# A change to a kernel

A Trainium2 kernel in raw Bass. Each change is traced through the code before it is run; then its result is given, and at the end why.

## The inputs

From the reference program:

~~~python
kernel_name = 'mk_early_fusion_d1_tok_img1024_r4_2035fe'
~~~

The reference program's inputs, by name, type and shape:

~~~text
x: float32 [8, 3, 256, 256]
txt: float32 [8, 77, 256]
L0_tok_scharr: float32 [2, 1, 3, 3]
L0_attn_ln_g: float32 [256]
L0_attn_ln_b: float32 [256]
L0_attn_mix_w: float32 [256, 1, 3]
L0_attn_mix_b: float32 [256]
L0_attn_Wi: float32 [256, 256]
L0_attn_bi: float32 [256]
L0_attn_Wsin: float32 [256, 64]
L0_attn_bsin: float32 [64]
L0_attn_Wd: float32 [256, 64]
L0_attn_bd: float32 [64]
L0_attn_Wsel: float32 [256, 64]
L0_attn_bsel: float32 [64]
L0_attn_Wso: float32 [64, 256]
L0_attn_bso: float32 [256]
L0_attn_Wg: float32 [256, 256]
L0_attn_bg: float32 [256]
L0_attn_Wout: float32 [256, 256]
L0_attn_bout: float32 [256]
L0_ffn_k0: bool [512, 1024]
L0_ffn_k1: bool [1024, 1024]
L0_ffn_k2: bool [1024, 256]
L0_ffn_s0: float32 []
L0_ffn_s1: float32 []
L0_ffn_s2: float32 []
~~~

## The kernel

This version passes the check below. Parts that the changes do not touch are left out, as marked.

~~~python
from contextlib import ExitStack
import concourse.bass as bass
from concourse import mybir
ALU = mybir.AluOpType
ACT = mybir.ActivationFunctionType
F32 = mybir.dt.float32
F16 = mybir.dt.float16
U8 = mybir.dt.uint8
P = 128
GRAY = (0.2989, 0.587, 0.114)
EPS = 1e-5
class Signal:
    def __init__(self, sem, per_batch, unit=1, start=0):
        self.sem, self.per_batch, self.unit, self.start = sem, per_batch, unit, start
    def at(self, batch, k):
# ... lines 16 to 27 stand in the diff
    NT = 3
    TW = TXT + 1
    NPAIR = NH // 2
    assert H == 2 * P and D == 2 * P and SD == P // 2 and TXT < P and S <= 512 and B % 2 == 0
    H2_SCALE = 0.125
    with ExitStack() as ctx:
        def sb(name, shape, dt=F32):
            return ctx.enter_context(nc.sbuf_tensor(name, shape, dt))
        def sem(name):
# ... lines 37 to 61 stand in the diff
        k1_raw = sb("k1_raw", [P, NH, HID], U8)
        k2_raw = sb("k2_raw", [P, NH, D], U8)
# ... lines 64 to 70 stand in the diff
        s_all = sb("s_all", [P, 2])
        img = sb("img", [P, 2, C, 2, D])
        gray_a = sb("gray_a", [P, 2, D])
        gray_b = sb("gray_b", [P, 2, D])
        gray = sb("gray", [P, 4, D + 2])
        edge = [sb(f"edge{c}", [P, 2, D]) for c in range(2)]
        edge_abs = [sb(f"edge_abs{c}", [P, 2, D]) for c in range(2)]
        h0 = sb("h0", [P, NT, D])
# ... lines 79 to 81 left out
        sq1 = sb("sq1", [P, NT])
        mean1 = sb("mean1", [P, NT])
        dvar1 = sb("dvar1", [P, NT])
# ... lines 85 to 91 stand in the diff
        mid = sb("mid", [P, NF, S])
        mixa = sb("mixa", [P, NF, S])
        mixT = sb("mixT", [P, NF, S])
        xs = sb("xs", [SD, S])
        dec = sb("dec", [SD, S])
        sel = sb("sel", [SD, S])
        nx = sb("nx", [SD, S])
# ... lines 99 to 105 left out
        h1 = sb("h1", [P, 2, NT, D])
# ... lines 107 to 109 left out
        sq2 = sb("sq2", [P, NT])
        mean2 = sb("mean2", [P, NT])
# ... lines 112 to 117 stand in the diff
        x2l = sb("x2l", [P, NF, SW], F16)
        r0h = sb("r0h", [P, NH, SW], F16)
        r0l = sb("r0l", [P, NH, SW], F16)
        r1h = sb("r1h", [P, NH, SW], F16)
        r1l = sb("r1l", [P, NH, SW], F16)
        outb = sb("outb", [P, NT, D])
# ... lines 124 to 146 stand in the diff
        x2h_ok = sig("x2h_ok", 1)
# ... lines 148 to 163 stand in the diff
        fin = sig("fin", 2, start=1)
        pow1 = sig("pow1", 1)
        pow2 = sig("pow2", 1)
        pe_t1 = sig("pe_t1", NF)
        pe_sd = sig("pe_sd", 2)
        pe_u = sig("pe_u", NF)
# ... lines 170 to 173 left out
        pe_f1 = sig("pe_f1", NPAIR)
        pe_f2 = sig("pe_f2", NPAIR)
        pe_f3 = sig("pe_f3", 2)
        def wait(eng, signal, batch, k):
            eng.wait_ge(signal.sem, signal.at(batch, k))
# ... lines 179 to 186 stand in the diff
            def load_image(n, par):
                if not (isinstance(n, int) and n < 2):
# ... lines 189 to 256 stand in the diff
                nc.gpsimd.tensor_tensor(rs1[:].rearrange("p a t -> p (a t)"), var1[:].rearrange("p a t -> p (a t)"),
                                        neg_half[:], ALU.pow).then_inc(pow1.sem, 1)
            def rsqrt2(n):
                wait(pool, ln2, n, NT + 6)
                nc.gpsimd.tensor_tensor(rs2[:], var2[:], neg_half[:, 0:NT], ALU.pow).then_inc(pow2.sem, 1)
# ... lines 262 to 264 left out
            with pool.Fori(0, B - 3, 2) as b0:
# ... lines 266 to 268 left out
            rsqrt2(B - 1)
        @block.scalar
        def _(act):
            act_fn = nc.scalar.activation
# ... lines 273 to 286 stand in the diff
                    act_fn(hT[:, f, 1:1 + H].rearrange("q (p j) -> q j p", j=2),
                           A[:, f, 0:H].rearrange("q (j p) -> q j p", j=2), ACT.Identity,
# ... lines 289 to 304 stand in the diff
                    act_fn(uT[:, f], A[:, f, 0:S], ACT.Tanh, bias=col_bi[:, f:f + 1]).then_inc(u_ok.sem, 1)
            def gate_g(n):
                for f in range(NF):
                    wait(act, pe_g, n, f + 1)
                    act_fn(gT[:, f], Bk[:, f, 0:S], ACT.Sigmoid, bias=col_bg[:, f:f + 1]).then_inc(g_ok.sem, 1)
            def x2_high(n):
                wait(act, pe_t2, n, 1)
                act_fn(x2h[:, :, 0:S], A[:, :, 0:S], ACT.Copy).then_inc(x2h_ok.sem, 1)
            def hidden_high(n, par, q, produced, dst, done):
                wait(act, produced, n, q + 1)
                act_fn(dst[:, 2 * q:2 * q + 2, 0:S], Q[(q + par) % 2][:, :, 0:S], ACT.Relu).then_inc(done.sem, 1)
            def h0_high(n, par, q):
                hidden_high(n, par, q, pe_f1, r0h, r0h_ok)
# ... lines 318 to 365 stand in the diff
            def gray_rest(n, par):
                wait(dve, gray_red, n, 1)
                V.scalar_tensor_tensor(gray_b[:], img[:, par, 1], GRAY[1], gray_a[:], ALU.mult, ALU.add).then_inc(gray_sum.sem, 1)
                wait(dve, gray_sum, n, 1)
                V.scalar_tensor_tensor(gray[:, 1:3, 1:D + 1], img[:, par, 2], GRAY[2], gray_b[:], ALU.mult, ALU.add).then_inc(gray_sum.sem, 1)
            order = [(1, 1), (1, 2), (0, 0), (0, 1), (0, 2), (2, 0), (2, 1), (2, 2)]
            def edges(n, first, last):
                for k in range(first, last):
                    c, (dy, dx) = k % 2, order[k // 2]
                    if k < 2:
                        wait(dve, edge_init, n, k + 1)
                    else:
                        wait(dve, edge_acc, n, k - 1)
                    if k == 4:
                        wait(dve, shifted, n, 4)
# ... lines 381 to 386 stand in the diff
            def moments(n, done, st, total, dif, sq, mean, dvar):
                wait(dve, done, n, NT)
                V.tensor_tensor(total[:], st[:, :, 1:3], st[:, :, 4:6], ALU.add).then_inc(done.sem, 1)
                V.tensor_tensor(dif[:], st[:, :, 1], st[:, :, 4], ALU.subtract).then_inc(done.sem, 1)
                wait(dve, done, n, NT + 2)
                V.tensor_tensor(sq[:], dif[:], dif[:], ALU.mult).then_inc(done.sem, 1)
                V.tensor_scalar(mean[:], total[:, :, 0], 0.5, None, ALU.mult).then_inc(done.sem, 1)
                wait(dve, done, n, NT + 3)
                V.scalar_tensor_tensor(dvar[:], sq[:], D / 4, total[:, :, 1], ALU.mult, ALU.add).then_inc(done.sem, 1)
                wait(dve, done, n, NT + 5)
            def norm1_stats(n):
                wait(dve, ld_txt, n, 1)
                wait(dve, tok_ok, n, 1)
                for t in range(NT):
                    V.bn_stats(st1[:, t], h0[:, t]).then_inc(ln1.sem, 1)
# ... lines 402 to 425 stand in the diff
                wait(dve, gates, n, 2)
                V.scalar_tensor_tensor(nx[:], dec[:], 1.0, xs[:], ALU.subtract, ALU.mult).then_inc(state.sem, 1)
                wait(dve, state, n, 1)
                V.tensor_tensor_scan(states[:], dec[:], nx[:], 0.0, ALU.mult, ALU.subtract).then_inc(state.sem, 1)
                wait(dve, gates, n, 3)
                wait(dve, state, n, 2)
                V.tensor_tensor(selst[:], states[:], sel[:], ALU.mult).then_inc(state.sem, 1)
            def blend(n):
                for f in range(NF):
                    wait(dve, pe_so, n, f + 1)
                    wait(dve, u_ok, n, f + 1)
                    V.scalar_tensor_tensor(yu[:, f], A[:, f, 0:S], col_bso[:, f:f + 1], uT[:, f],
                                           ALU.add, ALU.subtract).then_inc(yz.sem, 1)
                wait(dve, yz, n, NF)
                wait(dve, g_ok, n, NF)
                V.tensor_tensor(gyu[:], gT[:], yu[:], ALU.mult).then_inc(yz.sem, 1)
# ... lines 442 to 455 stand in the diff
                    wait(dve, h1_ok, n, t + 1)
# ... lines 457 to 467 stand in the diff
            def hidden_low(n, par, q, high_ok, high, dst, done):
                wait(dve, high_ok, n, q + 1)
                V.scalar_tensor_tensor(dst[:, 2 * q:2 * q + 2, 0:S], Q[(q + par) % 2][:, :, 0:S], 0.0,
                                       high[:, 2 * q:2 * q + 2, 0:S], ALU.max, ALU.subtract).then_inc(done.sem, 1)
            def h0_low(n, par, q):
                hidden_low(n, par, q, r0h_ok, r0h, r0l, r0l_ok)
            def h1_low(n, par, q):
                hidden_low(n, par, q, r1h_ok, r1h, r1l, r1l_ok)
            def finish(n, par):
                wait_before(dve, st_out, n)
                wait(dve, pe_f3, n, 1)
                V.scalar_tensor_tensor(outb[:, 0:2].rearrange("p t w -> p (t w)"), Q[par][:, 0, 0:2 * D],
                                       s_all[:, 1:2], h1[:, par, 0:2].rearrange("p t w -> p (t w)"),
                                       ALU.mult, ALU.add).then_inc(fin.sem, 1)
                wait(dve, pe_f3, n, 2)
                V.scalar_tensor_tensor(outb[0:TXT, 2], Q[par][0:TXT, 1, 0:D], s_all[0:TXT, 1:2],
# ... lines 484 to 560 stand in the diff
            step(B - 2, 0, tokens=False)
            step(B - 1, 1, mixer=False, tokens=False)
        @block.tensor
        def _(pe):
            mm = nc.tensor.matmul
            def transposes(bank, f, src):
                for t in range(NT):
                    rows = P if t < 2 else TW
# ... lines 569 to 574 stand in the diff
                        wait(pe, norm_ok, n, NT)
                    transposes(A, f, norm).then_inc(pe_t1.sem, 1)
            def project(dst, w, lo, width):
                for k in range(NF):
                    last = mm(dst, w[:, k, lo:lo + width], mixT[:, k], start=(k == 0), stop=(k == NF - 1))
                return last
# ... lines 581 to 588 left out
            def g_inputs(n):
                wait(pe, gates, n, 3)
                for f in range(NF):
                    project(Bk[:, f, 0:S], w_g, f * P, P).then_inc(pe_g.sem, 1)
# ... lines 593 to 597 left out
            def mixer_output(n):
                wait(pe, yz, n, NF + 2)
                for t in range(NT):
                    rows = P if t < 2 else TXT
                    for k in range(NF):
                        lhs = zT[:, k, t:H:2] if t < 2 else zT[:, k, H:S]
                        last = mm(Bk[0:rows, t // 2, (t % 2) * D:(t % 2 + 1) * D], lhs, w_out[:, k],
# ... lines 605 to 607 left out
            def transpose_norm2(n):
                wait(pe, norm2_ok, n, NT)
                for f in range(NF):
                    last = transposes(A, f, norm2)
                last.then_inc(pe_t2.sem, 1)
            def both(dst, lhs, k, high, low, first, last):
                mm(dst, lhs, high[:, k, 0:S], start=first, stop=False)
                return mm(dst, lhs, low[:, k, 0:S], start=False, stop=last)
# ... lines 616 to 626 stand in the diff
                                    k == 0, k == NF - 1)
                last.then_inc(pe_f1.sem, 1)
            def layer2(n, par, q):
                if q == 0:
                    wait(pe, r0l_ok, n, NPAIR - 1)
                if q >= 2:
                    wait(pe, r1l_ok, n, q - 1)
                for ks in (range(0, NH - 2), range(NH - 2, NH)):
# ... lines 635 to 638 left out
                    for m in range(2):
                        col = (2 * q + m) * P
                        for k in ks:
                            last = both(Q[(q + par) % 2][:, m, 0:S], w1[:, k, col:col + P], k, r0h, r0l,
                                        k == 0, k == NH - 1)
                last.then_inc(pe_f2.sem, 1)
            def layer3(n, par, ks):
                for t in range(NT):
                    rows = P if t < 2 else TXT
                    dst = Q[par][0:rows, t // 2, (t % 2) * D:(t % 2 + 1) * D]
                    for k in ks:
                        for part, r1 in enumerate((r1h, r1l)):
                            last = mm(dst, r1[:, k, t * P:t * P + rows], w2[:, k],
                                      start=(k == 0 and part == 0 and t != 1), stop=(k == NH - 1 and part == 1),
                                      skip_group_check=True)
                    if t > 0 and ks[-1] == NH - 1:
# ... lines 655 to 666 stand in the diff
                    u_inputs(n)
                    g_inputs(n)
                layer2(b, par, 1)
                if mixer:
# ... lines 671 to 675 left out
                wait(pe, r1l_ok, b, NPAIR - 1)
                layer3(b, par, range(0, NH - 2))
                if mixer:
                    transpose_norm2(n)
# ... lines 680 to 716 stand in the diff
    r = _run(nc, [arrays], core_ids=[0])
    return r.results[0]["out_0_dram"]
~~~

## The check

Each version is built for the chip and then run in the instruction-level simulator with its race detector on. The run must end, and the outputs must be finite and agree with the reference within bounds. A version can fail by a data race, a semaphore race, a deadlock, NaN or inf, wrong values, a read of memory that it has not written, or a refusal by the build. The simulator fills memory that was never written with NaN and refuses most reads of bytes that still belong to an earlier tile. The race detector takes semaphore waits and drains, with what follows from them, as order. Queue order serves between TensorE's matmuls and transposes, except in the row-tile case below; on another engine it does not order a compute instruction's write after an earlier compute instruction's read, whatever the distance. It also counts as data races, when nothing orders them, two engines on one PSUM bank and 32-partition quadrant, reads included; two matmuls from different row tiles of one tiling mode into one bank and quadrant; and two Pool instructions in which different Q7 cores both read or both write the same 16 partitions, the cores being counted from each operand's start partition. A wait on an engine's compute instruction covers its earlier compute instructions. Most reads of SBUF or PSUM bytes last written under another tensor's name are refused, padding included.

## Change 1, to the kernel above

~~~diff
--- before.py
+++ after.py
@@ -16,12 +16,21 @@
         return batch * (self.per_batch * self.unit) + (k * self.unit + self.start)
     def all_before(self, batch):
         return self.at(batch, 0)
-def early_fusion_kernel(nc, x, txt, scharr, ln_g, ln_b, mix_w, mix_b, Wi, bi, Wsin, bsin, Wd, bd,
-                        Wsel, bsel, Wso, bso, Wg, bg, Wout, bout, k0, k1, k2, s0, s1, s2, out):
+ROW_PARTS = (("scharr", 18), ("s", 3), ("bout", 256))
+COL_PARTS = (("ln_g", 2), ("ln_b", 2), ("mix_w", 6), ("mix_b", 2), ("bi", 2), ("bg", 2), ("bso", 2),
+             ("bsin_bd", 1), ("bsel", 1))
+W_PARTS = (("Wsin_Wd", 128), ("Wsel", 64), ("Wi", 256), ("Wg", 256))
+def spans(parts):
+    at, found = 0, {}
+    for name, width in parts:
+        found[name] = (at, at + width)
+        at += width
+    return found, at
+def early_fusion_kernel(nc, x, txt, row_pack, col_pack, w_pack, Wso, Wout, k0, k1, k2, out):
     B, C, H, D = x.shape
     TXT = txt.shape[1]
     S = H + TXT
-    SD = Wsin.shape[1]
+    SD = Wso.shape[0]
     HID = k0.shape[1]
     NF = D // P
     NH = HID // P
@@ -37,25 +46,31 @@
             return ctx.enter_context(nc.semaphore(name))
         def sig(name, per_batch, unit=1, start=0):
             return Signal(sem(name), per_batch, unit, start)
-        ident = sb("ident", [P, P])
+        identw = sb("identw", [P, P + 2])
+        ident = identw[:, 1:P + 1]
+        tap_diag = sb("tap_diag", [P, 3, 3, P])
+        tap_up = sb("tap_up", [P, 3, P])
+        tap_down = sb("tap_down", [P, 3, P])
         neg_half = sb("neg_half", [P, 2 * NT])
+        row_at, row_width = spans(ROW_PARTS)
+        col_at, col_width = spans(COL_PARTS)
+        w_at, w_width = spans(W_PARTS)
+        rows_all = sb("rows_all", [P, row_width])
+        cols = sb("cols", [P, col_width])
+        w_in = sb("w_in", [P, NF, w_width])
+        def col(name):
+            return cols[:, slice(*col_at[name])]
+        taps_in = rows_all[:, slice(*row_at["scharr"])]
+        s_in = rows_all[:, slice(*row_at["s"])]
+        row_bout = rows_all[:, slice(*row_at["bout"])]
+        col_g, col_b, col_mixb, col_bi, col_bg, col_bso = (
+            col(name) for name in ("ln_g", "ln_b", "mix_b", "bi", "bg", "bso"))
+        col_mixw = col("mix_w").rearrange("p (f t) -> p f t", t=3)
+        col_bsin = col("bsin_bd")[0:SD]
+        col_bd = col("bsin_bd")[SD:P]
+        col_bsel = col("bsel")[0:SD]
+        w_sd, w_sel, w_i, w_g = (w_in[:, :, slice(*w_at[name])] for name in ("Wsin_Wd", "Wsel", "Wi", "Wg"))
         taps = sb("taps", [P, 18])
-        taps_in = sb("taps_in", [P, 18])
-        col_g = sb("col_g", [P, NF])
-        col_b = sb("col_b", [P, NF])
-        col_mixw = sb("col_mixw", [P, NF, 3])
-        col_mixb = sb("col_mixb", [P, NF])
-        col_bi = sb("col_bi", [P, NF])
-        col_bg = sb("col_bg", [P, NF])
-        col_bso = sb("col_bso", [P, NF])
-        col_bsin = sb("col_bsin", [SD, 1])
-        col_bd = sb("col_bd", [P, 1])
-        col_bsel = sb("col_bsel", [SD, 1])
-        row_bout = sb("row_bout", [P, D])
-        w_i = sb("w_i", [P, NF, D])
-        w_g = sb("w_g", [P, NF, D])
-        w_sd = sb("w_sd", [P, NF, P])
-        w_sel = sb("w_sel", [P, NF, SD])
         w_so = sb("w_so", [SD, D])
         w_out = sb("w_out", [P, NF, D])
         k0_raw = sb("k0_raw", [P, 2 * NF, HID], U8)
@@ -64,7 +79,6 @@
         w0 = sb("w0", [P, NF, HID], F16)
         w1 = sb("w1", [P, NH, HID], F16)
         w2 = sb("w2", [P, NH, D], F16)
-        s_in = sb("s_in", [P, 3])
         sgn = sb("sgn", [P, 3])
         w1_aff = sb("w1_aff", [P, 2])
         s_mag = sb("s_mag", [P, 3])
@@ -85,7 +99,7 @@
         var1 = sb("var1", [P, 2, NT])
         rs1 = sb("rs1", [P, 2, NT])
         rs1p = sb("rs1p", [P, NT])
-        nmr = sb("nmr", [P, NT])
+        nmr = sb("nmr", [P, 2, NT])
         norm = sb("norm", [P, NT, D])
         res = sb("res", [P, NT, D])
         hT = sb("hT", [P, NF, S + 2])
@@ -112,6 +126,7 @@
         dvar2 = sb("dvar2", [P, NT])
         var2 = sb("var2", [P, NT])
         rs2 = sb("rs2", [P, NT])
+        nmr2 = sb("nmr2", [P, NT])
         norm2 = sb("norm2", [P, NT, D])
         SW = S + 1
         x2h = sb("x2h", [P, NF, SW], F16)
@@ -124,23 +139,32 @@
         A = ctx.enter_context(nc.psum_tensor("psA", [P, 2, 512], F32))
         Bk = ctx.enter_context(nc.psum_tensor("psB", [P, 2, 512], F32))
         Q = [ctx.enter_context(nc.psum_tensor(f"psQ{i}", [P, 2, 512], F32)) for i in range(2)]
-        ld_small = sem("ld_small")
-        ld_mixw = sem("ld_mixw")
+        ld_row = sem("ld_row")
+        ld_col = sem("ld_col")
+        ld_win = sem("ld_win")
+        ld_wout = sem("ld_wout")
         ld_k = [sem(f"ld_k{i}") for i in range(3)]
         cleared = sem("cleared")
         ident_set = sem("ident_set")
         prep = sem("prep")
         w0_part = sem("w0_part")
+        tap_base = sem("tap_base")
+        tap_mats = sem("tap_mats")
+        first_init = sem("first_init")
+        first_acc = sem("first_acc")
+        first_conv = sem("first_conv")
         w_ready = [sem(f"w_ready{i}") for i in range(3)]
         ld_img = sig("ld_img", 1, 16)
         ld_txt = sig("ld_txt", 1, 16)
         shifted = sig("shifted", 4, 16)
         st_out = sig("st_out", 2, 16, start=16)
         gray_red = sig("gray_red", 1)
-        edge_init = sig("edge_init", 2)
+        edge_init = sig("edge_init", 2, start=-4)
         edge_abs_ok = sig("edge_abs_ok", 2)
         hT_ok = sig("hT_ok", 2 * NF)
         mid_ok = sig("mid_ok", NF)
+        norm_ok = sig("norm_ok", NT)
+        norm2_ok = sig("norm2_ok", NT)
         gates = sig("gates", 3)
         u_ok = sig("u_ok", NF)
         g_ok = sig("g_ok", NF)
@@ -148,16 +172,15 @@
         r0h_ok = sig("r0h_ok", NPAIR)
         r1h_ok = sig("r1h_ok", NPAIR)
         gray_sum = sig("gray_sum", 2)
-        edge_acc = sig("edge_acc", 16)
+        edge_acc = sig("edge_acc", 16, start=-32)
         tok_ok = sig("tok_ok", 1)
         ln1 = sig("ln1", NT + 9)
-        norm_ok = sig("norm_ok", 2 * NT)
+        res_ok = sig("res_ok", NT)
         mix = sig("mix", 2 * NF)
         state = sig("state", 3)
         yz = sig("yz", NF + 2)
         h1_ok = sig("h1_ok", NT)
-        ln2 = sig("ln2", NT + 6)
-        norm2_ok = sig("norm2_ok", NT)
+        ln2 = sig("ln2", NT + 7)
         x2l_ok = sig("x2l_ok", 1)
         r0l_ok = sig("r0l_ok", NPAIR)
         r1l_ok = sig("r1l_ok", NPAIR)
@@ -179,8 +202,6 @@
         def wait_before(eng, signal, batch):
             if not (isinstance(batch, int) and batch < 1):
                 eng.wait_ge(signal.sem, signal.all_before(batch))
-        N_SMALL = 15
-        N_MIXW = 7
         block = ctx.enter_context(nc.Block())
         @block.sync
         def _(sp):
@@ -189,68 +210,47 @@
                     wait(sp, gray_sum, n - 2, 2)
                 sp.dma_start(img[:, par], x[n].rearrange("c (p j) w -> p c j w", j=2)).then_inc(ld_img.sem, 16)
             def load_text(n):
+                wait_before(sp, res_ok, n)
                 wait_before(sp, norm_ok, n)
                 sp.dma_start(h0[0:TXT, 2], txt[n]).then_inc(ld_txt.sem, 16)
             def shift_rows(n):
                 wait(sp, gray_sum, n, 2)
                 lo, hi = 112, P - 1
                 sp.dma_start(gray[1:1 + lo, 0, 1:D + 1], gray[0:lo, 2, 1:D + 1]).then_inc(shifted.sem, 16)
+                sp.dma_start(gray[1 + lo:1 + hi, 0, 1:D + 1], gray[lo:hi, 2, 1:D + 1]).then_inc(shifted.sem, 16)
                 sp.dma_start(gray[0:lo, 3, 1:D + 1], gray[1:1 + lo, 1, 1:D + 1]).then_inc(shifted.sem, 16)
-                sp.dma_start(gray[1 + lo:1 + hi, 0, 1:D + 1], gray[lo:hi, 2, 1:D + 1]).then_inc(shifted.sem, 16)
                 sp.dma_start(gray[lo:hi, 3, 1:D + 1], gray[1 + lo:1 + hi, 1, 1:D + 1]).then_inc(shifted.sem, 16)
-            def store(n):
-                wait(sp, fin, n, 1)
-                sp.dma_start(out[n, 0:H].rearrange("(p j) w -> p j w", j=2), outb[:, 0:2]).then_inc(st_out.sem, 16)
-                wait(sp, fin, n, 2)
-                sp.dma_start(out[n, H:S], outb[0:TXT, 2]).then_inc(st_out.sem, 16)
-            sp.sem_inc(st_out.sem, st_out.start)
+            sp.dma_start(rows_all[:], row_pack.partition_broadcast(P)).then_inc(ld_row, 16)
             load_image(0, 0)
-            sp.dma_start(taps_in[:], scharr.rearrange("a b c d -> (a b c d)").partition_broadcast(P)).then_inc(ld_small, 16)
-            sp.dma_start(row_bout[:], bout.partition_broadcast(P)).then_inc(ld_small, 16)
-            for i, s in enumerate((s0, s1, s2)):
-                sp.dma_start(s_in[:, i:i + 1], s.partition_broadcast(P)).then_inc(ld_small, 16)
-            sp.wait_ge(cleared, 2)
+            sp.dma_start(cols[:], col_pack).then_inc(ld_col, 16)
+            sp.wait_ge(cleared, 1)
             load_text(0)
-            for dst, src in ((col_g, ln_g), (col_b, ln_b), (col_mixb, mix_b), (col_bi, bi), (col_bg, bg), (col_bso, bso)):
-                sp.dma_start(dst[:], src.rearrange("(f p) -> p f", p=P), allow_slow_non_contiguous=True).then_inc(ld_small, 16)
-            sp.dma_start(col_mixw[:], mix_w.rearrange("(f p) a t -> p f (a t)", p=P)).then_inc(ld_small, 16)
-            for dst, src in ((col_bsin[:], bsin), (col_bd[SD:P], bd), (col_bsel[:], bsel)):
-                sp.dma_start(dst, src.rearrange("(p a) -> p a", a=1)).then_inc(ld_small, 16)
-            sp.dma_start(w_sd[:, :, 0:SD], Wsin.rearrange("(f p) n -> p f n", p=P)).then_inc(ld_mixw, 16)
-            sp.dma_start(w_sd[:, :, SD:P], Wd.rearrange("(f p) n -> p f n", p=P)).then_inc(ld_mixw, 16)
-            sp.dma_start(w_sel[:], Wsel.rearrange("(f p) n -> p f n", p=P)).then_inc(ld_mixw, 16)
-            sp.dma_start(w_i[:], Wi.rearrange("(f p) n -> p f n", p=P)).then_inc(ld_mixw, 16)
-            sp.dma_start(w_g[:], Wg.rearrange("(f p) n -> p f n", p=P)).then_inc(ld_mixw, 16)
+            load_image(1, 1)
+            sp.dma_start(w_in[:], w_pack.rearrange("(f p) n -> p f n", p=P)).then_inc(ld_win, 16)
             shift_rows(0)
-            load_image(1, 1)
-            sp.dma_start(w_so[:], Wso).then_inc(ld_mixw, 16)
-            sp.dma_start(w_out[:], Wout.rearrange("(f p) n -> p f n", p=P)).then_inc(ld_mixw, 16)
-            sp.dma_start(k0_raw[:], k0.rearrange("(f p) n -> p f n", p=P)).then_inc(ld_k[0], 16)
-            sp.dma_start(k1_raw[:], k1.rearrange("(f p) n -> p f n", p=P)).then_inc(ld_k[1], 16)
-            sp.dma_start(k2_raw[:], k2.rearrange("(f p) n -> p f n", p=P)).then_inc(ld_k[2], 16)
+            sp.dma_start(w_so[:], Wso).then_inc(ld_wout, 16)
+            sp.dma_start(w_out[:], Wout.rearrange("(f p) n -> p f n", p=P)).then_inc(ld_wout, 16)
+            for i, (raw, k) in enumerate(((k0_raw, k0), (k1_raw, k1), (k2_raw, k2))):
+                sp.dma_start(raw[:], k.rearrange("(f p) n -> p f n", p=P)).then_inc(ld_k[i], 16)
+            shift_rows(1)
             load_text(1)
-            shift_rows(1)
             with sp.Fori(0, B - 3, 2) as b0:
                 for par in range(2):
                     b = b0 + par
                     load_image(b + 2, par)
                     load_text(b + 2)
                     shift_rows(b + 2)
-                    store(b)
-            store(B - 2)
-            store(B - 1)
-            sp.wait_ge(st_out.sem, st_out.at(B - 1, 2))
         @block.gpsimd
         def _(pool):
+            nc.gpsimd.memset(h0[:, 2], 0.0).then_inc(cleared, 1)
+            nc.gpsimd.memset(identw[:], 0.0).then_inc(ident_set, 1)
+            pool.wait_ge(ident_set, 1)
+            nc.gpsimd.affine_select(out=identw[:], in_=identw[:], compare_op=ALU.not_equal, fill=1.0, base=1,
+                                    pattern=[[-1, P + 2]], channel_multiplier=1).then_inc(ident_set, 1)
             nc.gpsimd.memset(gray[:], 0.0).then_inc(cleared, 1)
-            nc.gpsimd.memset(h0[:, 2], 0.0).then_inc(cleared, 1)
             nc.gpsimd.memset(neg_half[:], -0.5).then_inc(cleared, 1)
             nc.gpsimd.memset(hT[:], 0.0).then_inc(cleared, 1)
             nc.gpsimd.memset(h1[:, :, 2], 0.0).then_inc(cleared, 1)
-            nc.gpsimd.memset(ident[:], 0.0).then_inc(ident_set, 1)
-            pool.wait_ge(ident_set, 1)
-            nc.gpsimd.affine_select(out=ident[:], in_=ident[:], compare_op=ALU.not_equal, fill=1.0, base=0,
-                                    pattern=[[-1, P]], channel_multiplier=1).then_inc(ident_set, 1)
             pool.wait_ge(cleared, 5)
             def rsqrt1(n):
                 wait(pool, ln1, n, NT + 7)
@@ -273,14 +273,33 @@
             def gray_first(n, par):
                 wait(act, ld_img, n, 1)
                 act_fn(gray_a[:], img[:, par, 0], ACT.Copy, scale=GRAY[0]).then_inc(gray_red.sem, 1)
-            def edge_first(n):
+            def edge_first(n, c, done):
                 wait(act, gray_sum, n, 2)
-                for c in range(2):
-                    act_fn(edge[c][:], gray[:, 1:3, 0:D], ACT.Copy, scale=taps[:, 9 * c + 3:9 * c + 4]).then_inc(edge_init.sem, 1)
+                act_fn(edge[c][:], gray[:, 1:3, 0:D], ACT.Copy, scale=taps[:, 9 * c + 3:9 * c + 4]).then_inc(done, 1)
             def edge_fold(n):
                 for c in range(2):
                     wait(act, edge_acc, n, 15 + c)
                     act_fn(edge_abs[c][:], edge[c][:], ACT.Abs).then_inc(edge_abs_ok.sem, 1)
+            def edge_fold_first(n):
+                act.wait_ge(first_conv, n + 1)
+                act_fn(edge_abs[0][:].rearrange("p a b -> p (a b)"), Q[n][:, 0], ACT.Abs).then_inc(edge_abs_ok.sem, 1)
+                act.wait_ge(first_acc, 8 * (n + 1))
+                act_fn(edge_abs[1][:], edge[1][:], ACT.Abs).then_inc(edge_abs_ok.sem, 1)
+            def normalize(n):
+                wait(act, ln1, n, NT + 8)
+                for t in range(NT):
+                    act_fn(norm[:, t], h0[:, t], ACT.Identity, scale=rs1[:, 1, t:t + 1],
+                           bias=nmr[:, 1, t:t + 1]).then_inc(norm_ok.sem, 1)
+            def normalize2(n, par):
+                wait(act, ln2, n, NT + 7)
+                for t in range(NT):
+                    act_fn(norm2[:, t], h1[:, par, t], ACT.Identity, scale=rs2[:, t:t + 1],
+                           bias=nmr2[:, t:t + 1]).then_inc(norm2_ok.sem, 1)
+            def store(n):
+                wait(act, fin, n, 1)
+                act.dma_start(out[n, 0:H].rearrange("(p j) w -> p j w", j=2), outb[:, 0:2]).then_inc(st_out.sem, 16)
+                wait(act, fin, n, 2)
+                act.dma_start(out[n, H:S], outb[0:TXT, 2]).then_inc(st_out.sem, 16)
             def to_feature_major(n):
                 for f in range(NF):
                     wait(act, pe_t1, n, f + 1)
@@ -289,16 +308,15 @@
                            scale=col_g[:, f:f + 1], bias=col_b[:, f:f + 1]).then_inc(hT_ok.sem, 1)
                     act_fn(hT[:, f, 1 + H:1 + S], A[:, f, H:S], ACT.Identity,
                            scale=col_g[:, f:f + 1], bias=col_b[:, f:f + 1]).then_inc(hT_ok.sem, 1)
-                for f in range(NF):
                     wait(act, hT_ok, n, 2 * f + 2)
                     act_fn(mid[:, f], hT[:, f, 1:1 + S], ACT.Identity,
                            scale=col_mixw[:, f, 1:2], bias=col_mixb[:, f:f + 1]).then_inc(mid_ok.sem, 1)
             def gate_state(n):
                 wait(act, pe_sd, n, 1)
-                act_fn(dec[:], Bk[SD:P, 0, 0:S], ACT.Sigmoid, bias=col_bd[SD:P]).then_inc(gates.sem, 1)
-                act_fn(xs[:], Bk[0:SD, 0, 0:S], ACT.Tanh, bias=col_bsin[:]).then_inc(gates.sem, 1)
+                act_fn(dec[:], Bk[SD:P, 0, 0:S], ACT.Sigmoid, bias=col_bd).then_inc(gates.sem, 1)
+                act_fn(xs[:], Bk[0:SD, 0, 0:S], ACT.Tanh, bias=col_bsin).then_inc(gates.sem, 1)
                 wait(act, pe_sd, n, 2)
-                act_fn(sel[:], Bk[0:SD, 1, 0:S], ACT.Sigmoid, bias=col_bsel[:]).then_inc(gates.sem, 1)
+                act_fn(sel[:], Bk[0:SD, 1, 0:S], ACT.Sigmoid, bias=col_bsel).then_inc(gates.sem, 1)
             def gate_u(n):
                 for f in range(NF):
                     wait(act, pe_u, n, f + 1)
@@ -318,48 +336,69 @@
             def h1_high(n, par, q):
                 hidden_high(n, par, q, pe_f2, r1h, r1h_ok)
             def step(b, par, mixer=True, tokens=True):
-                n, t = b + 1, b + 2
-                for q in range(NPAIR):
-                    h0_high(b, par, q)
+                n, t, other = b + 1, b + 2, 1 - par
+                h0_high(b, par, 0)
+                if tokens:
+                    gray_first(t, par)
+                h0_high(b, par, 1)
+                h0_high(b, par, 2)
+                if tokens:
+                    edge_first(t, 0, edge_init.sem)
+                h0_high(b, par, 3)
                 if mixer:
                     to_feature_major(n)
                 if tokens:
-                    gray_first(t, par)
-                    edge_first(t)
+                    edge_first(t, 1, edge_init.sem)
                 h1_high(b, par, 0)
                 if mixer:
                     gate_state(n)
                     gate_u(n)
                     gate_g(n)
                 h1_high(b, par, 1)
+                if tokens:
+                    edge_fold(t)
                 h1_high(b, par, 2)
                 if tokens:
-                    edge_fold(t)
+                    normalize(t)
                 h1_high(b, par, 3)
                 if mixer:
+                    normalize2(n, other)
                     x2_high(n)
+                store(b)
+            def w1_convert(k):
+                act_fn(w1[:, k], k1_raw[:, k], ACT.Identity, scale=w1_aff[:, 0:1], bias=w1_aff[:, 1:2]).then_inc(w_ready[1], 1)
+            act.wait_ge(prep, 1)
+            act.wait_ge(ident_set, 2)
+            for dy in range(3):
+                for dx in range(3):
+                    act_fn(tap_diag[:, dy, dx], ident, ACT.Copy,
+                           scale=taps[:, 3 * dy + dx:3 * dy + dx + 1]).then_inc(tap_base, 1)
             gray_first(0, 0)
-            act.wait_ge(prep, 1)
-            edge_first(0)
-            edge_fold(0)
-            act.wait_ge(ld_small, 16 * N_SMALL)
+            edge_first(0, 1, first_init)
+            gray_first(1, 1)
+            edge_fold_first(0)
+            normalize(0)
+            act.wait_ge(ld_col, 16)
             act.wait_ge(cleared, 5)
             to_feature_major(0)
-            gray_first(1, 1)
-            edge_first(1)
+            edge_first(1, 1, first_init)
             gate_state(0)
+            gate_g(0)
             gate_u(0)
-            gate_g(0)
-            edge_fold(1)
+            edge_fold_first(1)
             act.wait_ge(prep, 5)
             act.wait_ge(ld_k[1], 16)
-            act_fn(w1[:], k1_raw[:], ACT.Identity, scale=w1_aff[:, 0:1], bias=w1_aff[:, 1:2]).then_inc(w_ready[1], 1)
+            for k in range(NH // 2):
+                w1_convert(k)
+            normalize2(0, 0)
             x2_high(0)
+            normalize(1)
             with act.Fori(0, B - 3, 2) as b0:
                 for par in range(2):
                     step(b0 + par, par)
             step(B - 2, 0, tokens=False)
             step(B - 1, 1, mixer=False, tokens=False)
+            act.wait_ge(st_out.sem, st_out.at(B - 1, 2))
         @block.vector
         def _(dve):
             V = nc.vector
@@ -381,6 +420,18 @@
                     tap = 9 * c + 3 * dy + dx
                     V.scalar_tensor_tensor(edge[c][:], gray[:, dy:dy + 2, dx:dx + D], taps[:, tap:tap + 1], edge[c][:],
                                            ALU.mult, ALU.add).then_inc(edge_acc.sem, 1)
+            def edges_first(n, first, last):
+                for k in range(first, last):
+                    if k == 0:
+                        dve.wait_ge(first_init, n + 1)
+                    else:
+                        dve.wait_ge(first_acc, 8 * n + k)
+                    if k == 2:
+                        wait(dve, shifted, n, 4)
+                    dy, dx = order[k]
+                    tap = 9 + 3 * dy + dx
+                    V.scalar_tensor_tensor(edge[1][:], gray[:, dy:dy + 2, dx:dx + D], taps[:, tap:tap + 1], edge[1][:],
+                                           ALU.mult, ALU.add).then_inc(first_acc, 1)
             def tokens_done(n):
                 wait(dve, edge_abs_ok, n, 2)
                 V.tensor_tensor(h0[:, 0:2], edge_abs[0][:], edge_abs[1][:], ALU.add).then_inc(tok_ok.sem, 1)
@@ -402,24 +453,22 @@
                 moments(n, ln1, st1, sum1, dif1, sq1, mean1, dvar1)
                 V.tensor_scalar(var1[:, 0], dvar1[:], 1.0 / D, EPS, ALU.mult, ALU.add).then_inc(ln1.sem, 1)
                 V.tensor_scalar(var1[:, 1], dvar1[:], (1.0 + EPS) / D, EPS * EPS, ALU.mult, ALU.add).then_inc(ln1.sem, 1)
-            def norm1_apply(n):
+            def norm1_bias(n):
                 wait(dve, pow1, n, 1)
+                V.scalar_tensor_tensor(nmr[:], mean1[:].unsqueeze(1).to_broadcast([P, 2, NT]), -1.0, rs1[:],
+                                       ALU.mult, ALU.mult).then_inc(ln1.sem, 1)
                 V.tensor_scalar(rs1p[:], rs1[:, 0], 1.0, None, ALU.add).then_inc(ln1.sem, 1)
+            def norm1_residual(n):
+                wait(dve, ln1, n, NT + 9)
                 for t in range(NT):
-                    V.tensor_scalar(norm[:, t], h0[:, t], mean1[:, t:t + 1], rs1[:, 1, t:t + 1],
-                                    ALU.subtract, ALU.mult).then_inc(norm_ok.sem, 1)
-                wait(dve, ln1, n, NT + 8)
-                V.scalar_tensor_tensor(nmr[:], mean1[:], -1.0, rs1[:, 0], ALU.mult, ALU.mult).then_inc(ln1.sem, 1)
-                for t in range(NT):
-                    V.scalar_tensor_tensor(res[:, t], h0[:, t], rs1p[:, t:t + 1], row_bout[:],
-                                           ALU.mult, ALU.add).then_inc(norm_ok.sem, 1)
+                    V.scalar_tensor_tensor(res[:, t], h0[:, t], rs1p[:, t:t + 1], row_bout,
+                                           ALU.mult, ALU.add).then_inc(res_ok.sem, 1)
             def mix_tokens(n):
                 for f in range(NF):
                     wait(dve, mid_ok, n, f + 1)
                     V.scalar_tensor_tensor(mixa[:, f], hT[:, f, 0:S], col_mixw[:, f, 0:1], mid[:, f],
                                            ALU.mult, ALU.add).then_inc(mix.sem, 1)
-                for f in range(NF):
-                    wait(dve, mix, n, f + 1)
+                    wait(dve, mix, n, 2 * f + 1)
                     V.scalar_tensor_tensor(mixT[:, f], hT[:, f, 2:S + 2], col_mixw[:, f, 2:3], mixa[:, f],
                                            ALU.mult, ALU.add).then_inc(mix.sem, 1)
             def scan_states(n):
@@ -442,14 +491,13 @@
                 wait(dve, yz, n, NF + 1)
                 V.tensor_tensor(zT[:], gyu[:], uT[:], ALU.add).then_inc(yz.sem, 1)
             def residual(n, par):
-                wait(dve, ln1, n, NT + 9)
-                wait(dve, norm_ok, n, 2 * NT)
+                wait(dve, res_ok, n, NT)
                 for t in range(NT):
                     if t != 1:
                         wait(dve, pe_out, n, t // 2 + 1)
                     rows = P if t < 2 else TXT
                     src = Bk[0:rows, t // 2, (t % 2) * D:(t % 2 + 1) * D]
-                    V.scalar_tensor_tensor(h1[0:rows, par, t], src, nmr[0:rows, t:t + 1], res[0:rows, t],
+                    V.scalar_tensor_tensor(h1[0:rows, par, t], src, nmr[0:rows, 0, t:t + 1], res[0:rows, t],
                                            ALU.add, ALU.add).then_inc(h1_ok.sem, 1)
             def norm2_stats(n, par):
                 for t in range(NT):
@@ -457,11 +505,9 @@
                     V.bn_stats(st2[:, t], h1[:, par, t]).then_inc(ln2.sem, 1)
                 moments(n, ln2, st2, sum2, dif2, sq2, mean2, dvar2)
                 V.tensor_scalar(var2[:], dvar2[:], 1.0 / D, EPS, ALU.mult, ALU.add).then_inc(ln2.sem, 1)
-            def norm2_apply(n, par):
+            def norm2_bias(n):
                 wait(dve, pow2, n, 1)
-                for t in range(NT):
-                    V.tensor_scalar(norm2[:, t], h1[:, par, t], mean2[:, t:t + 1], rs2[:, t:t + 1],
-                                    ALU.subtract, ALU.mult).then_inc(norm2_ok.sem, 1)
+                V.scalar_tensor_tensor(nmr2[:], mean2[:], -1.0, rs2[:], ALU.mult, ALU.mult).then_inc(ln2.sem, 1)
             def x2_low(n):
                 wait(dve, x2h_ok, n, 1)
                 V.tensor_tensor(x2l[:, :, 0:S], A[:, :, 0:S], x2h[:, :, 0:S], ALU.subtract).then_inc(x2l_ok.sem, 1)
@@ -484,77 +530,98 @@
                                        h1[0:TXT, par, 2], ALU.mult, ALU.add).then_inc(fin.sem, 1)
             def step(b, par, mixer=True, tokens=True):
                 n, t, other = b + 1, b + 2, 1 - par
-                for q in range(NPAIR):
-                    h0_low(b, par, q)
+                h0_low(b, par, 0)
+                if tokens:
+                    gray_rest(t, par)
+                h0_low(b, par, 1)
+                h0_low(b, par, 2)
+                h0_low(b, par, 3)
+                if tokens:
+                    edges(t, 0, 1)
                 if mixer:
                     mix_tokens(n)
                 if tokens:
-                    gray_rest(t, par)
-                    edges(t, 0, 2)
+                    edges(t, 1, 2)
                 h1_low(b, par, 0)
+                if tokens:
+                    edges(t, 2, 3)
                 if mixer:
                     scan_states(n)
                 if tokens:
-                    edges(t, 2, 10)
+                    edges(t, 3, 15)
                 h1_low(b, par, 1)
+                if tokens:
+                    edges(t, 15, 16)
                 if mixer:
                     blend(n)
                 if tokens:
-                    edges(t, 10, 16)
+                    tokens_done(t)
+                    norm1_stats(t)
                 h1_low(b, par, 2)
-                if tokens:
-                    tokens_done(t)
                 if mixer:
                     residual(n, other)
                     norm2_stats(n, other)
-                    norm2_apply(n, other)
+                if tokens:
+                    norm1_bias(t)
+                if mixer:
+                    norm2_bias(n)
+                if tokens:
+                    norm1_residual(t)
                 h1_low(b, par, 3)
-                if tokens:
-                    norm1_stats(t)
                 if mixer:
                     x2_low(n)
-                if tokens:
-                    norm1_apply(t)
                 finish(b, par)
             dve.sem_inc(fin.sem, fin.start)
-            dve.wait_ge(cleared, 5)
-            dve.wait_ge(ld_small, 16 * N_SMALL)
-            V.tensor_scalar(taps[:], taps_in[:], 0.5, None, ALU.mult).then_inc(prep, 1)
-            V.tensor_scalar(sgn[:], s_in[:], 0.0, None, ALU.is_ge).then_inc(prep, 1)
+            dve.wait_ge(ld_row, 16)
+            V.tensor_scalar(taps[:], taps_in, 0.5, None, ALU.mult).then_inc(prep, 1)
+            V.tensor_scalar(sgn[:], s_in, 0.0, None, ALU.is_ge).then_inc(prep, 1)
             dve.wait_ge(prep, 2)
             V.tensor_scalar(sgn[:], sgn[:], 2.0, -1.0, ALU.mult, ALU.add).then_inc(prep, 1)
             dve.wait_ge(prep, 3)
             V.tensor_scalar(w1_aff[:, 0:1], sgn[:, 1:2], 2.0 * H2_SCALE, None, ALU.mult).then_inc(prep, 1)
             V.tensor_scalar(w1_aff[:, 1:2], sgn[:, 1:2], -H2_SCALE, None, ALU.mult).then_inc(prep, 1)
-            V.tensor_tensor(s_mag[:], s_in[:], sgn[:], ALU.mult).then_inc(prep, 1)
+            V.tensor_tensor(s_mag[:], s_in, sgn[:], ALU.mult).then_inc(prep, 1)
             dve.wait_ge(prep, 6)
             V.scalar_tensor_tensor(s_all[:, 0:1], s_mag[:, 0:1], 8.0 / H2_SCALE, s_mag[:, 1:2], ALU.mult, ALU.mult).then_inc(prep, 1)
             dve.wait_ge(prep, 7)
-            V.tensor_tensor(s_all[:, 1:2], s_all[:, 0:1], s_in[:, 2:3], ALU.mult).then_inc(prep, 1)
+            V.tensor_tensor(s_all[:, 1:2], s_all[:, 0:1], rows_all[:, row_at["s"][0] + 2:row_at["s"][1]], ALU.mult).then_inc(prep, 1)
+            dve.wait_ge(ident_set, 2)
+            for dx in range(3):
+                dve.wait_ge(tap_base, 7 + dx)
+                V.scalar_tensor_tensor(tap_up[:, dx], identw[:, 0:P], taps[:, dx:dx + 1], tap_diag[:, 2, dx],
+                                       ALU.mult, ALU.add).then_inc(tap_mats, 1)
+                V.scalar_tensor_tensor(tap_down[:, dx], identw[:, 2:P + 2], taps[:, 6 + dx:7 + dx], tap_diag[:, 0, dx],
+                                       ALU.mult, ALU.add).then_inc(tap_mats, 1)
+            dve.wait_ge(cleared, 5)
             gray_rest(0, 0)
-            edges(0, 0, 16)
+            edges_first(0, 0, 8)
             tokens_done(0)
             norm1_stats(0)
-            norm1_apply(0)
+            norm1_bias(0)
+            norm1_residual(0)
+            gray_rest(1, 1)
             mix_tokens(0)
-            gray_rest(1, 1)
-            edges(1, 0, 8)
+            edges_first(1, 0, 5)
             scan_states(0)
-            edges(1, 8, 16)
+            edges_first(1, 5, 8)
+            blend(0)
             tokens_done(1)
-            blend(0)
+            norm1_stats(1)
+            residual(0, 0)
+            norm2_stats(0, 0)
+            norm1_bias(1)
+            norm2_bias(0)
+            norm1_residual(1)
             dve.wait_ge(ld_k[0], 16)
             V.tensor_tensor(w0[:], k0_raw[:, 0:NF], k0_raw[:, NF:2 * NF], ALU.subtract).then_inc(w0_part, 1)
             dve.wait_ge(w0_part, 1)
             V.tensor_scalar(w0[:], w0[:], sgn[:, 0:1], None, ALU.mult).then_inc(w_ready[0], 1)
-            residual(0, 0)
-            norm2_stats(0, 0)
-            norm2_apply(0, 0)
+            x2_low(0)
+            dve.wait_ge(ld_k[1], 16)
+            for k in range(NH // 2, NH):
+                V.tensor_scalar(w1[:, k], k1_raw[:, k], w1_aff[:, 0:1], w1_aff[:, 1:2], ALU.mult, ALU.add).then_inc(w_ready[1], 1)
             dve.wait_ge(ld_k[2], 16)
             V.tensor_scalar(w2[:], k2_raw[:], 2.0, -1.0, ALU.mult, ALU.add).then_inc(w_ready[2], 1)
-            norm1_stats(1)
-            x2_low(0)
-            norm1_apply(1)
             with dve.Fori(0, B - 3, 2) as b0:
                 for par in range(2):
                     step(b0 + par, par)
@@ -569,6 +636,18 @@
                     last = nc.tensor.transpose(bank[:, f, t * P:t * P + rows], src[0:rows, t, f * P:(f + 1) * P],
                                                ident[0:rows, 0:rows])
                 return last
+            def conv_first(n):
+                wait(pe, gray_sum, n, 2)
+                for out_slot in range(2):
+                    for dx in range(3):
+                        for in_slot in range(2):
+                            if in_slot == out_slot:
+                                m = tap_diag[:, 1, dx]
+                            else:
+                                m = tap_up[:, dx] if in_slot else tap_down[:, dx]
+                            last = mm(Q[n][:, 0, out_slot * D:(out_slot + 1) * D], m, gray[:, 1 + in_slot, dx:dx + D],
+                                      start=(dx == 0 and in_slot == 0), stop=(dx == 2 and in_slot == 1))
+                last.then_inc(first_conv, 1)
             def transpose_norm1(n):
                 for f in range(NF):
                     if f == 0:
@@ -616,11 +695,11 @@
             def layer1(n, par, q):
                 if q == 0:
                     wait(pe, x2l_ok, n, 1)
-                elif q == 1:
-                    wait_before(pe, fin, n)
-                else:
+                elif q >= 2:
                     wait(pe, r0l_ok, n, q - 1)
                 for m in range(2):
+                    if q == 1 and not (isinstance(n, int) and n < 1):
+                        wait(pe, fin, n - 1, m + 1)
                     for k in range(NF):
                         col = (2 * q + m) * P
                         last = both(Q[(q + par) % 2][:, m, 0:S], w0[:, k, col:col + P], k, x2h, x2l,
@@ -655,12 +734,10 @@
                         last.then_inc(pe_f3.sem, 1)
             def step(b, par, mixer=True):
                 n = b + 1
-                layer1(b, par, 0)
-                layer1(b, par, 1)
-                layer1(b, par, 2)
+                for q in range(NPAIR):
+                    layer1(b, par, q)
                 if mixer:
                     transpose_norm1(n)
-                layer1(b, par, 3)
                 layer2(b, par, 0)
                 if mixer:
                     state_inputs(n)
@@ -680,37 +757,52 @@
                 wait(pe, r1l_ok, b, NPAIR)
                 layer3(b, par, range(NH - 2, NH))
             pe.wait_ge(ident_set, 2)
+            pe.wait_ge(tap_mats, 6)
+            conv_first(0)
             transpose_norm1(0)
-            pe.wait_ge(ld_mixw, 16 * N_MIXW)
+            conv_first(1)
+            pe.wait_ge(ld_win, 16)
             state_inputs(0)
+            g_inputs(0)
             u_inputs(0)
-            g_inputs(0)
+            pe.wait_ge(ld_wout, 32)
             state_output(0)
             mixer_output(0)
             transpose_norm2(0)
             pe.wait_ge(w_ready[0], 1)
-            pe.wait_ge(w_ready[1], 1)
+            pe.wait_ge(w_ready[1], NH)
             pe.wait_ge(w_ready[2], 1)
             with pe.Fori(0, B - 3, 2) as b0:
                 for par in range(2):
                     step(b0 + par, par)
             step(B - 2, 0)
             step(B - 1, 1, mixer=False)
-_INS = ['x', 'txt', 'L0_tok_scharr', 'L0_attn_ln_g', 'L0_attn_ln_b', 'L0_attn_mix_w', 'L0_attn_mix_b', 'L0_attn_Wi',
-        'L0_attn_bi', 'L0_attn_Wsin', 'L0_attn_bsin', 'L0_attn_Wd', 'L0_attn_bd', 'L0_attn_Wsel', 'L0_attn_bsel',
-        'L0_attn_Wso', 'L0_attn_bso', 'L0_attn_Wg', 'L0_attn_bg', 'L0_attn_Wout', 'L0_attn_bout', 'L0_ffn_k0',
-        'L0_ffn_k1', 'L0_ffn_k2', 'L0_ffn_s0', 'L0_ffn_s1', 'L0_ffn_s2']
+_AS_THEY_ARE = ['x', 'txt', 'L0_attn_Wso', 'L0_attn_Wout', 'L0_ffn_k0', 'L0_ffn_k1', 'L0_ffn_k2']
 def kernel(**inputs):
     import numpy as _np
     import concourse.bacc as _bacc
     from concourse import mybir as _mybir
     from concourse.bass_utils import run_bass_kernel_spmd as _run
+    def by_feature(v):
+        v = _np.asarray(v)
+        return v.reshape(2, P, -1).transpose(1, 0, 2).reshape(P, -1)
+    a = {name.removeprefix('L0_attn_'): _np.asarray(v) for name, v in inputs.items()}
+    half = a['bsel'].shape[0]
+    packs = {
+        'row_pack': _np.concatenate([a['L0_tok_scharr'].ravel()] + [a[f'L0_ffn_s{i}'].reshape(1) for i in range(3)]
+                                    + [a['bout']]),
+        'col_pack': _np.concatenate(
+            [by_feature(a[n]) for n in ('ln_g', 'ln_b', 'mix_w', 'mix_b', 'bi', 'bg', 'bso')]
+            + [_np.concatenate([a['bsin'], a['bd']]).reshape(P, 1), _np.resize(a['bsel'], P).reshape(P, 1)], axis=1),
+        'w_pack': _np.concatenate([a[n] for n in ('Wsin', 'Wd', 'Wsel', 'Wi', 'Wg')], axis=1),
+    }
+    ordered = {n: inputs[n] for n in _AS_THEY_ARE[:2]} | packs | {n: inputs[n] for n in _AS_THEY_ARE[2:]}
     nc = _bacc.Bacc("TRN2", target_bir_lowering=False, num_devices=1)
     arrays, args = {}, []
-    for name in _INS:
-        a = _np.ascontiguousarray(inputs[name])
-        arrays[f"in_{name}_dram"] = a
-        args.append(nc.dram_tensor(f"in_{name}_dram", a.shape, _mybir.dt.from_np(a.dtype), kind="ExternalInput").ap())
+    for name, v in ordered.items():
+        v = _np.ascontiguousarray(v)
+        arrays[f"in_{name}_dram"] = v
+        args.append(nc.dram_tensor(f"in_{name}_dram", v.shape, _mybir.dt.from_np(v.dtype), kind="ExternalInput").ap())
     shape = (inputs['x'].shape[0], inputs['x'].shape[2] + inputs['txt'].shape[1], inputs['x'].shape[3])
     args.append(nc.dram_tensor("out_0_dram", shape, _mybir.dt.float32, kind="ExternalOutput").ap())
     early_fusion_kernel(nc, *args)
~~~

### Trace

1. Hunks in order.
- Inputs are packed on the host. New tables are ROW_PARTS, COL_PARTS and W_PARTS, with views into `rows_all`, `cols` and `w_in`.
- `identw` [P, P+2] replaces `ident`; new matrices are `tap_diag`, `tap_up` and `tap_down`.
- `nmr` becomes [P,2,NT] and `nmr2` is new.
- New semaphores: `ld_row`, `ld_col`, `ld_win`, `ld_wout`, `tap_base`, `tap_mats`, `first_*`. `edge_init` gets start -4 and `edge_acc` start -32.
- `norm_ok` and `norm2_ok` move to ScalarE; `res_ok` is new; `ln2` grows to NT+7.
- Sync: fewer loads, `load_image(1, 1)` earlier, `store` and the `st_out` preset removed.
- GpSimd: memsets reordered.
- ScalarE: tap diagonals, normalisations, half of the `w1` conversion, and `store`.
- VectorE: `edges_first`, bias forms, a new order.
- TensorE: `conv_first` into Q[n] bank 0, a finer `fin` wait in layer1, a new order.

2. Packs and views. Row width is 18+3+256 = 277, column width 2+2+6+2+2+2+2+1+1 = 20, weight width 128+64+256+256 = 704. The host concatenates in the same orders. `bsel` is resized to 128 rows and read in [0:SD]. `bd` lands in rows 64 to 127, matching `col("bsin_bd")[SD:P]`. The DMAs write under the names `rows_all`, `cols` and `w_in`, and the reads sit behind `ld_row`, `ld_col` and `ld_win`. VectorE's later read of `row_bout` is behind its own `ld_row` wait. The mapping holds.

3. Identity. `base=1`, pattern -1, channel multiplier 1 gives 1 + p - c, so the one lies at c = p+1. `identw[:, 1:P+1]` is the identity. `identw[:, 0:P]` has ones at m = p+1, so output m takes input row m-1: the slot-1 row above slot 0, weighted by dy=0, plus `tap_diag[:, 2, dx]` for in-slot 1, out-slot 1... Correction: `tap_up` is used for in-slot 1, out-slot 0. There the same p is one row below (dy=2, the diagonal) and p-1 is one row above (dy=0, `taps[dx]`). Both terms match. `tap_down` mirrors it with `taps[6+dx]` and dy=0. The convolution is right.

4. Could `conv_first` race? Q[0] and Q[1] bank 0 are written by TensorE behind `tap_mats` 6 and `gray_sum`. ScalarE reads them after `first_conv` n+1. The first main-loop matmuls into Q follow `x2l_ok`, which depends on ScalarE's `x2_high`, issued after both folds. `gray` is rewritten by `gray_rest(1)` only after `tokens_done(0)` waits on `edge_abs_ok`, which follows `first_conv`. Ordered.

5. Do the shifted starts agree? `edge_init` at batch 2 is 4-4 = 0, so k=0 waits for 1, met by `edge_first(2,0)`; k=1 waits for 2. `edge_acc` at batch 2 is 32-32 = 0. `first_acc` reaches 8 after batch 0 and 16 after batch 1, and the folds wait for 8 and 16. The counts close.

6. Does `edge[1]` suffer a write after read on ScalarE's queue? `edge_first(1, 1, first_init)` waits `gray_sum(1,2)`, and VectorE issues that after `tokens_done(0)`, which waited for the fold. In the loop the same chain runs through `tokens_done(t-1)`. Closed.

7. h0 and norm. `normalize(0)` reads h0 after `ln1` NT+8 = 11, set by the `nmr` instruction. `load_text(1)` waits for both `res_ok` and `norm_ok` of batch 0. `tokens_done(1)` waits for `edge_abs_ok(1)`, which ScalarE issues after `normalize(0)`. No uncovered rewrite is seen.

8. Is `load_image(1, 1)` safe earlier? Formerly it came after `shift_rows(0)`, whose `gray_sum(0,2)` wait implied image 0 had landed. Now only `sp.wait_ge(cleared, 1)` lies between the two, both raising `ld_img` by 16, while ScalarE waits `ld_img` >= 16. The Trainium skill's DMA page warns that two DMAs in flight on one semaphore can fill each other's count. This is a possible semaphore race, depending on whether the simulator treats DMAs of one queue as completing in order.

9. The store credit. `st_out = sig("st_out", 2, 16, start=16)` is an unchanged line, so `at(n, 0)` = 32n + 16. The removed sync line `sp.sem_inc(st_out.sem, st_out.start)` supplied the 16. Is it re-created? ScalarE's body goes from `act_fn = nc.scalar.activation` to its definitions, then to a printed start-up beginning `act.wait_ge(prep, 1)`; no `sem_inc` appears. VectorE keeps only `dve.sem_inc(fin.sem, fin.start)`. GpSimd's printed lines have none, and its unprinted lines are unchanged; the old counts already included the full 16 from sync.

10. First trip with that value. VectorE's `finish(b, par)` calls `wait_before(dve, st_out, n)`. Inside the Fori the batch is a loop expression, so the `isinstance(batch, int)` escape does not apply and a wait is emitted. For b=0 it is `st_out` >= 16, with the semaphore at 0. The only increments come from ScalarE's `store(0)`, which first waits `fin.at(0,1)` = 0+1+1 = 2. `fin` holds the preset 1; the next increment is in `finish(0)`, behind the blocked wait. VectorE waits for ScalarE and ScalarE for VectorE.

11. Could anything else free it? TensorE's new waits for n=0 are `fin.at(-1, 1)` = 0 and `fin.at(-1, 2)` = 1, met by the preset, so it proceeds but adds nothing to `st_out`. The end shows the same shortage: ScalarE waits for `at(B-1, 2)` = 32B+16, while B pairs of stores give 32B.

12. Start-up order elsewhere: `w_ready[1]` gets NH/2 from ScalarE and NH/2 from VectorE, and TensorE waits for NH. The start-up therefore reaches the loop, and the cycle of step 10 is met at the first `finish`.

13. Forecast. The missing initial 16 on `st_out` stops every schedule in batch 0. The shared `ld_img` count is earlier, but rests on how the detector treats one queue's DMAs, so a semaphore race is the second possibility. The expected outcome is a hang between VectorE's store wait and ScalarE's `fin` wait.

Verdict before the run: it deadlocks (chance of passing: 3 in 100).

### Result

The version failed with a semaphore race.

~~~text
SemaphoreRace: Activation (I-218) waits for semaphore $119 ld_img >= 16, which can be met by SP (I-53) (incremented it to 16) and also by SP (I-57) (incremented it to 32): on hardware the wait may pass after either.
~~~

## Trying a fix

Step 8 found it: SP I-53 and I-57 are the unordered `load_image(0, 0)` and `load_image(1, 1)`, either able to meet Activation I-218's `ld_img` >= 16. SP must wait for image 0. Steps 9 to 11 also hold, so ScalarE restores the missing `st_out` preset.

~~~diff
--- before.py
+++ after.py
@@ -226,4 +226,5 @@
             sp.wait_ge(cleared, 1)
             load_text(0)
+            wait(sp, ld_img, 0, 1)
             load_image(1, 1)
             sp.dma_start(w_in[:], w_pack.rearrange("(f p) n -> p f n", p=P)).then_inc(ld_win, 16)
@@ -368,4 +369,5 @@
             def w1_convert(k):
                 act_fn(w1[:, k], k1_raw[:, k], ACT.Identity, scale=w1_aff[:, 0:1], bias=w1_aff[:, 1:2]).then_inc(w_ready[1], 1)
+            act.sem_inc(st_out.sem, st_out.start)
             act.wait_ge(prep, 1)
             act.wait_ge(ident_set, 2)
~~~

Image 1's increment now follows image 0's counted 16, and later image loads follow `shift_rows`, so `ld_img` closes. The preset meets the first `st_out` >= 16; B store pairs then reach 32B + 16. The new SP wait needs only an issued DMA and adds no cycle. Remaining risk lies in the left-out waits and in `fin` evaluated at batch -1. Chance of passing: 80 in 100.

The patched version passed the check.

The run confirms that both edits together pass; the patched version was not run on a chip. The SP wait cures the race. It keeps `load_image(1, 1)` ahead of `shift_rows(0)`, but gives up the overlap of the first two image loads, and SP issues the `w_in` load, too, only after image 0 has landed. A semaphore per parity would avoid that order. No run tested either edit alone, so the preset's need rests on the code.

## Why change 1 failed

The deciding rule is in the Trainium skill's DMA page: the engines of a DMA finish independently, so two DMAs in flight on one semaphore can fill each other's count, and one issuing queue does not order their completions. Before the change, the wait inside `shift_rows(0)` kept the second load back until ScalarE had waited for the first. A chip could be harmed: `gray_first(0, 0)` could read parts of `img` before they land (not run).

The trace in hindsight. Step 8 found the place and the page's warning, then left it open as "depending on whether the simulator treats DMAs of one queue as completing in order". The skill page already says that completion is not FIFO per issuing engine, so queue order could not protect the wait. With only `cleared` between the two loads, the race at start-up was certain from the code.

Step 13 then ranked it below the hang, although step 8's wait comes at ScalarE's first image and the hang only at the first `finish`.

The finding of steps 9 to 11, that the `st_out` preset is missing, is sound by the code. The first run stopped on the race, so the hang itself was never shown by a run. The patched version adds `act.sem_inc(st_out.sem, st_out.start)` and so does not have it.

To carry over. When a DMA is moved ahead of a wait that showed an earlier DMA on the same semaphore had landed, check whether both can now be in flight. If they can, a wait for the first one's count does not prove that the first has landed, even with both on one queue.
